# A change to a kernel

A Trainium2 kernel in Tile for eight cores. Each change is traced through the code before it is run; then its result is given, and at the end why.

## The inputs

From the reference program:

~~~python
kernel_name = 'mk_recurrent_d1_jaxref_r8_89405d'
_drawn_inputs = setup_float32
def setup_float32(seed: int=0):
    np.random.seed(seed)
    _w = jnp.asarray
    def _L0_attn_setup():
        import jax, jax.numpy as jnp
        import numpy as np
        D = 128
        H = 16
        DH = D // H
        key = jax.random.key(0)
        ks = jax.random.split(key, 7)
        s = 0.02
        return {'z': jax.random.normal(ks[0], (8, 128, D), dtype=jnp.float32), 'ln_w': jnp.ones((D,), dtype=jnp.float32), 'ln_b': jnp.zeros((D,), dtype=jnp.float32), 'W_qkv': jax.random.normal(ks[1], (D, 3 * D), dtype=jnp.float32) * s, 'b_qkv': jnp.zeros((3 * D,), dtype=jnp.float32), 'W_proj': jax.random.normal(ks[2], (D, D), dtype=jnp.float32) * s, 'b_proj': jnp.zeros((D,), dtype=jnp.float32)}
    _L0_attn_in = _L0_attn_setup()
    def _L0_ffn_setup():
        import jax, jax.numpy as jnp
        import numpy as np
        from jax import lax
        D = 128
        H = 512
        E = 8
        TOPK = 2
        key = jax.random.key(0)
        ks = jax.random.split(key, 7)
        s = 0.02
        return {'x': jax.random.normal(ks[0], (2, 256, D), dtype=jnp.float32), 'W1': jax.random.normal(ks[1], (E, D, H), dtype=jnp.float32) * s, 'b1': jnp.zeros((E, H), dtype=jnp.float32), 'W2': jax.random.normal(ks[2], (E, H, D), dtype=jnp.float32) * s, 'b2': jnp.zeros((E, D), dtype=jnp.float32), 'Wr': jax.random.normal(ks[3], (D, E), dtype=jnp.float32) * s, 'br': jnp.zeros((E,), dtype=jnp.float32)}
    _L0_ffn_in = _L0_ffn_setup()
    _d = {'L0_attn_z': _L0_attn_in['z'], 'L0_attn_ln_w': _L0_attn_in['ln_w'], 'L0_attn_ln_b': _L0_attn_in['ln_b'], 'L0_attn_W_qkv': _L0_attn_in['W_qkv'], 'L0_attn_b_qkv': _L0_attn_in['b_qkv'], 'L0_attn_W_proj': _L0_attn_in['W_proj'], 'L0_attn_b_proj': _L0_attn_in['b_proj'], 'L0_ffn_W1': _L0_ffn_in['W1'], 'L0_ffn_b1': _L0_ffn_in['b1'], 'L0_ffn_W2': _L0_ffn_in['W2'], 'L0_ffn_b2': _L0_ffn_in['b2'], 'L0_ffn_Wr': _L0_ffn_in['Wr'], 'L0_ffn_br': _L0_ffn_in['br']}
    _x0 = _d['L0_attn_z']
    _d['L0_attn_z'] = jax.random.normal(jax.random.fold_in(jax.random.key(0), 1), (4, 1024, 128), dtype=_x0.dtype)
    del _x0
    return _d
def setup_float32(seed=0):
    import zlib
    import numpy as np
    out = dict(_drawn_inputs(seed))
    spreads = {'L0_attn_ln_w': (1.0, 0.6),
     'L0_attn_ln_b': (0.0, 0.8),
     'L0_attn_b_qkv': (0.0, 0.8),
     'L0_attn_b_proj': (0.0, 0.8),
     'L0_ffn_b1': (0.0, 0.8),
     'L0_ffn_b2': (0.0, 0.1),
     'L0_ffn_br': (0.0, 0.1)}
    factors = {'L0_attn_W_qkv': 8.0, 'L0_attn_W_proj': 8.0, 'L0_ffn_W1': 2.961, 'L0_ffn_W2': 2.671}
    for name, (base, spread) in spreads.items():
        noise = np.random.default_rng([zlib.crc32(name.encode()), seed]).standard_normal(out[name].shape)
        drawn = base * np.exp(spread * noise) if base else spread * noise
        out[name] = jnp.asarray(drawn.astype(out[name].dtype))
    for name, factor in factors.items():
        out[name] = (out[name] * factor).astype(out[name].dtype)
    return out
def setup_inputs():
    return {k: jnp.asarray(v).astype(jnp.bfloat16) for k, v in setup_float32(0).items()}
~~~

## The kernel

This version passes the check below. Parts that the changes do not touch are left out, as marked.

~~~python
import math
from contextlib import ExitStack
import concourse.bass as bass
import concourse.tile as tile
from concourse import mybir
from concourse.libnrt import (
    PhysicalAddress,
    get_dma_mask_from_physical,
    logical_to_physical_core_id,
)
FP32 = mybir.dt.float32
BF16 = mybir.dt.bfloat16
# ... lines 13 to 16 left out
AX = mybir.AxisListType
P = 128
D = 128
H = 16
DH = 8
E = 8
HID = 512
EPS = 1e-5
LOG2E = 1.4426950408889634
QSCALE = 128.0 * LOG2E / math.sqrt(DH)
EXP_SCALE = math.log(2.0) / 128.0
EXP_STEPS = (0, 43, 85)
EXP_W = (331 / 1024, 259.5 / 1024, 206 / 1024)
EXP_BIAS = 127 * 128
DEN_LO = 1e-30
DEN_HI = 1e30
def input_shard_spec():
    return {"L0_attn_z": (("core_a", "core_b"), None, None)}
def kernel(tc, ins, outs):
# ... lines 36 to 50 stand in the diff
    xall = const.tile([P, 8, D], BF16, name="xall")
    w1raw = const.tile([P, E, HID], BF16, name="w1raw")
    w1last = const.tile([P, E, HID], BF16, name="w1last")
    w1 = const.tile([P, E, HID], BF16, name="w1")
    w2 = const.tile([P, E, 4, D], BF16, name="w2")
    wqkv = const.tile([P, 3 * D], BF16, name="wqkv")
    wp = const.tile([P, D], BF16, name="wp")
    wr = const.tile([P, E], BF16, name="wr")
    b2 = const.tile([E, D], BF16, name="b2")
# ... lines 60 to 62 left out
    bqk = const.tile([1, 2 * D], BF16, name="bqk")
    bpb = const.tile([P, D], BF16, name="bpb")
    brb = const.tile([P, E], BF16, name="brb")
    W1 = ins["L0_ffn_W1"]
    W2 = ins["L0_ffn_W2"]
    row = lambda ap: ap.rearrange("(o c) -> o c", o=1)
    col = lambda ap: ap.rearrange("(p o) -> p o", o=1)
    nc.sync.dma_start(out=xall[:, 0:4, :], in_=z[0, bass.ds(off_own, 512), :].rearrange("(p n) d -> p n d", n=4))
    nc.sync.dma_start(out=xall[:, 4:8, :], in_=z[0, bass.ds(off_oth, 512), :].rearrange("(p n) d -> p n d", n=4))
    def load_w1(eng, e0, e1):
# ... lines 73 to 198 stand in the diff
    wts = const.tile([P, 4, E], FP32, name="wts")
    wtb = const.tile([P, 4, E], BF16, name="wtb")
    wT = const.tile([E, 512], BF16, name="wT")
    yacc = const.tile([P, 4, D], FP32, name="yacc")
    qp = const.tile([P, 4, 2, 512], BF16, name="qp")
    kp = const.tile([P, 4, 1024], BF16, name="kp")
    w1v = w1[:].rearrange("p e (h c) -> p e c h", c=4)
    def zn_half(hf):
        tp = transpose4(zp, hf * 4)
        nc.vector.tensor_scalar(out=znT[:, hf * 512:(hf + 1) * 512], in0=tp[:], scalar1=lnw32[:, 0:1],
                                scalar2=lnw32[:, 1:2], op0=ALU.mult, op1=ALU.add)
    def router():
        rps = psA.tile([P, 5, E], FP32, name="rps", tag="av")
        for n in range(4):
# ... lines 213 to 224 stand in the diff
        msk = work.tile([P, 4, E], FP32, name="msk", tag="msk")
        nc.vector.tensor_tensor(out=msk[:], in0=lg[:], in1=top8[:, :, 1:2].broadcast_to([P, 4, E]), op=ALU.is_ge)
        nc.vector.tensor_sub(lg[:], lg[:], top8[:, :, 0:1].broadcast_to([P, 4, E]))
        th = work.tile([P, 4, E], FP32, name="th", tag="th")
        nc.scalar.activation(th[:], lg[:], ACT.Tanh, scale=0.5)
        dn = work.tile([P, 4, E], FP32, name="dn", tag="dn")
        nc.vector.tensor_scalar(out=dn[:], in0=th[:], scalar1=-1.0, scalar2=1.0, op0=ALU.mult, op1=ALU.add)
        nc.vector.reciprocal(dn[:], dn[:])
        nc.vector.scalar_tensor_tensor(out=lg[:], in0=th[:], scalar=1.0, in1=dn[:], op0=ALU.add, op1=ALU.mult)
        nc.vector.tensor_mul(lg[:], lg[:], msk[:])
        rsum = work.tile([P, 4], FP32, name="rsum", tag="rsum")
        nc.vector.tensor_reduce(out=rsum[:], in_=lg[:], axis=AX.X, op=ALU.add)
        nc.vector.reciprocal(rsum[:], rsum[:])
        nc.vector.tensor_mul(wts[:], lg[:], rsum[:].rearrange("p (n o) -> p n o", o=1).broadcast_to([P, 4, E]))
        nc.vector.tensor_copy(wtb[:], wts[:])
        tp2 = psA.tile([E, 512], BF16, name="tp2", tag="av")
        for n in range(4):
            nc.tensor.transpose(tp2[:, n * P:(n + 1) * P], wtb[:, n, :], ident)
        nc.vector.tensor_copy(wT[:], tp2[:])
        yps = psA.tile([P, 4, D], FP32, name="yps", tag="av")
        for n in range(4):
            nc.tensor.matmul(yps[:, n, :], lhsT=wT[:, n * P:(n + 1) * P], rhs=b2[:], start=(n == 0), stop=True,
                             skip_group_check=True)
        nc.vector.tensor_copy(yacc[:], yps[:])
    def qk_bias():
        bcol_ps = psA.tile([P, 8], FP32, name="bcol_ps", tag="av")
        for i, (bp_) in enumerate((bqp, bkp)):
            for g in range(4):
                nc.tensor.matmul(bcol_ps[:, i * 4 + g:i * 4 + g + 1], lhsT=bp_[:, g].rearrange("p j r -> p (j r)"),
                                 rhs=one[:], start=True, stop=True)
        nc.vector.tensor_copy(bcol[:], bcol_ps[:])
    class Gelu:
        def __init__(self, e, cp, hts):
            self.e, self.cp, self.hts = e, cp, hts
        def fill(self):
            self.ps = psS.tile([P, 1024], FP32, name="hp", tag="S")
            for ci in range(2):
                c = self.cp * 2 + ci
                sl = self.ps[:, ci * 512:(ci + 1) * 512]
                nc.tensor.matmul(sl, lhsT=w1v[:, self.e, c, :], rhs=xnT[:], start=True, stop=True)
        def act(self):
            ht = htp.tile([P, 1024], BF16, name="ht", tag="ht")
            nc.scalar.activation(ht[:], self.ps[:], ACT.Gelu)
            self.hts[self.cp] = ht
        def use(self):
            if self.cp == 0:
                return
            e, hts = self.e, self.hts
            yps = psA.tile([P, 4, D], FP32, name="yps", tag="av")
            for n in range(4):
                for c in range(4):
                    nc.tensor.matmul(yps[:, n, :],
# ... lines 277 to 285 stand in the diff
        def fill(self):
            self.ps = psS.tile([P, 1024], FP32, name="kps", tag="S")
            for i in range(2):
                nc.tensor.matmul(self.ps[:, i * 512:(i + 1) * 512], lhsT=wkp[:, self.g].rearrange("p j r -> p (j r)"),
                                 rhs=znT[:, i * 512:(i + 1) * 512], start=True, stop=True)
        def act(self):
            nc.vector.tensor_scalar(out=kp[:, self.g, :], in0=self.ps[:], scalar1=bcol[:, 4 + self.g:5 + self.g],
# ... lines 293 to 311 stand in the diff
            for c in range(8):
                nc.tensor.matmul(self.ps[:, c * P:(c + 1) * P], lhsT=znT[:, c * P:(c + 1) * P],
                                 rhs=wqkv[:, 256:384], start=(c % 4 == 0), stop=True, skip_group_check=True)
# ... lines 315 to 328 stand in the diff
        def jobs(self, qb, on_dve=()):
            return [ExpJob(self, qb, g, cp, hp, (g * 8 + cp * 2 + hp) in on_dve)
                    for g in range(4) for cp in range(4) for hp in range(2)]
    class ExpJob:
        def __init__(self, att, qb, g, cp, hp, dve):
            self.att, self.qb, self.g, self.cp, self.hp, self.dve = att, qb, g, cp, hp, dve
            self.lag = 3 if dve else 0
        def fill(self):
            self.ps = psS.tile([P, 2, 2, 256], FP32, name="S", tag="S")
            for ci in range(2):
                c = self.cp * 2 + ci
                for jj in range(2):
                    r = 64 * jj
                    nc.tensor.matmul(self.ps[:, jj, ci, :], lhsT=kp[r:r + 64, self.g, c * P:(c + 1) * P],
                                     rhs=self.att.qt[r:r + 64, self.g, self.hp, self.qb * 256:(self.qb + 1) * 256],
                                     start=True, stop=True)
        def act(self):
            if self.dve:
                u = utp.tile([P, 3, 2, 2, 256], I16, name="u", tag="u")
                nc.vector.tensor_scalar(out=u[:, 0], in0=self.ps[:], scalar1=EXP_BIAS, scalar2=0.0, op0=ALU.add,
                                        op1=ALU.max)
# ... lines 350 to 356 stand in the diff
                self.terms = [(vaug, pt)]
        def use(self):
            att, cp, hp, g = self.att, self.cp, self.hp, self.g
            key = (self.qb, g)
            start = key not in att.av
            if start:
                att.av[key] = psA.tile([P, 2, 256], FP32, name="av", tag="av")
                att.left[key] = 8
            av = att.av[key]
            for t, (v, p) in enumerate(self.terms):
                for jj in range(2):
                    h = g * 4 + jj * 2 + hp
                    for ci in range(2):
                        r = 32 * (jj * 2 + ci)
                        nc.tensor.matmul(av[r:r + 32, hp, :], lhsT=v[:, cp * 2 + ci, h, :], rhs=p[:, jj, ci, :],
# ... lines 372 to 396 stand in the diff
        for k in range(min(3, n)):
            jobs[k].fill()
        for k in range(0, n + 6, 2):
            for m in (k, k + 1):
# ... lines 401 to 409 stand in the diff
        assert not late
    class Do:
        def __init__(self, *fns):
            self.fns = fns
        def fill(self):
            pass
        def act(self):
            pass
        def use(self):
            for f in self.fns:
                f()
# ... lines 421 to 498 stand in the diff
            for g in range(4):
                for j in range(4):
                    r = 32 * j
                    sp = psS.tile([P, 1024], FP32, name="sp", tag="S")
                    for i in range(2):
                        nc.tensor.matmul(sp[:, i * 512:(i + 1) * 512], lhsT=qp[r:r + 8, g, j % 2, n * P:(n + 1) * P],
                                         rhs=kp[r:r + 8, g, i * 512:(i + 1) * 512], start=True, stop=True)
                    mx = work.tile([P, 1], FP32, name="mx", tag="mx")
                    nc.vector.tensor_reduce(out=mx[:], in_=sp[:], axis=AX.X, op=ALU.max)
                    nc.vector.tensor_scalar(out=smax[:, n, g, r + 8:r + 9], in0=mx[:], scalar1=-1.0, scalar2=None,
                                            op0=ALU.mult)
        for g in range(4):
            tp = psA.tile([P, 512], BF16, name="tp", tag="av")
            for n in range(4):
                nc.tensor.transpose(tp[:, n * P:(n + 1) * P], smax[:, n, g, :], ident)
# ... lines 514 to 543 stand in the diff
~~~

## The check

Each version is built for the chip and then run in the instruction-level simulator with its race detector on. The run must end, and the outputs must be finite and agree with the reference within bounds. A version can fail by a data race, a semaphore race, a deadlock, NaN or inf, wrong values, a read of memory that it has not written, or a refusal by the build. The simulator fills memory that was never written with NaN and refuses most reads of bytes that still belong to an earlier tile. Tile gives a tile its slot at its first write; tiles of one tag take their slots in the order in which the code first writes them, while other ready work may be reordered; a deadlock over slots is found when the kernel is built.

## Change 1, to the kernel above

~~~diff
--- before.py
+++ after.py
@@ -36,15 +36,19 @@
     nc = tc.nc
     out = outs[0]
     z = ins["L0_attn_z"]
+    ET = mybir.EngineType
     pid = nc.sync.partition_id()
     half = nc.sync.snap(pid % 2)
     off_own = half * 512
     off_oth = 512 - half * 512
     ctx = ExitStack()
+    order_ctx = ExitStack()
+    order_ctx.enter_context(tc.manual_schedule(engines={ET.PE, ET.Activation, ET.DVE, ET.Pool}))
     const = ctx.enter_context(tc.tile_pool(name="const", bufs=1))
     work = ctx.enter_context(tc.tile_pool(name="work", bufs=2))
     ptp = ctx.enter_context(tc.tile_pool(name="ptp", bufs=6))
     utp = ctx.enter_context(tc.tile_pool(name="utp", bufs=4))
+    ywp = ctx.enter_context(tc.tile_pool(name="ywp", bufs=4))
     htp = ctx.enter_context(tc.tile_pool(name="htp", bufs=6))
     psS = ctx.enter_context(tc.tile_pool(name="psS", bufs=3, space=bass.MemoryType.PSUM))
     psA = ctx.enter_context(tc.tile_pool(name="psA", bufs=2, space=bass.MemoryType.PSUM))
@@ -73,126 +77,124 @@
         eng.dma_start(out=w1raw[:, e0:e1, :], in_=W1[e0:e1].rearrange("e d h -> d e h"))
         eng.dma_start(out=w1last[0:127, e0:e1, :],
                       in_=W1[e0:e1, 127, :].rearrange("(o e) h -> o e h", o=1).broadcast_to([127, e1 - e0, HID]))
-    load_w1(nc.scalar, 0, 2)
-    nc.scalar.dma_start(out=w1[127:128], in_=ins["L0_ffn_b1"].rearrange("(o e) h -> o e h", o=1))
+    nc.scalar.preload_act_table(ACT.Sqrt)
     nc.scalar.dma_start(out=lnw[:], in_=col(ins["L0_attn_ln_w"]))
     nc.scalar.dma_start(out=lnb[:], in_=col(ins["L0_attn_ln_b"]))
+    load_w1(nc.scalar, 0, 2)
+    nc.sync.dma_start(out=w1[127:128], in_=ins["L0_ffn_b1"].rearrange("(o e) h -> o e h", o=1))
     nc.sync.dma_start(out=wqkv[:], in_=ins["L0_attn_W_qkv"][:, :])
     nc.sync.dma_start(out=wr[:], in_=ins["L0_ffn_Wr"][:, :])
+    nc.sync.dma_start(out=bqk[:], in_=row(ins["L0_attn_b_qkv"][0:2 * D]))
     nc.sync.dma_start(out=brb[:], in_=row(ins["L0_ffn_br"]).broadcast_to([P, E]))
-    nc.sync.dma_start(out=bqk[:], in_=row(ins["L0_attn_b_qkv"][0:2 * D]))
     load_w1(nc.sync, 2, 5)
     nc.sync.dma_start(out=w2[:, 0:4], in_=W2[0:4].rearrange("e (p c) d -> p e c d", c=4))
+    nc.sync.dma_start(out=b2[:], in_=ins["L0_ffn_b2"][:, :])
     load_w1(nc.sync, 5, 8)
-    nc.sync.dma_start(out=b2[:], in_=ins["L0_ffn_b2"][:, :])
     nc.sync.dma_start(out=w2[:, 4:8], in_=W2[4:8].rearrange("e (p c) d -> p e c d", c=4))
     nc.sync.dma_start(out=wp[:], in_=ins["L0_attn_W_proj"][:, :])
     nc.sync.dma_start(out=bv[:], in_=col(ins["L0_attn_b_qkv"][2 * D:3 * D]))
     nc.sync.dma_start(out=bpb[:], in_=row(ins["L0_attn_b_proj"]).broadcast_to([P, D]))
-    identf = const.tile([P, 64], FP32, name="identf")
-    ident = identf[:].bitcast(BF16)
-    nc.gpsimd.memset(identf[:], 0.0)
+    def zeros(shape, name):
+        n = math.prod(shape[1:])
+        t = const.tile([shape[0], n // 2], FP32, name=name)
+        nc.gpsimd.memset(t[:], 0.0)
+        return t[:].bitcast(BF16)
+    warm = const.tile([P, 512], BF16, name="warm")
+    nc.vector.memset(warm[:], 0.0)
+    ident = zeros([P, P], "ident")
     nc.gpsimd.affine_select(out=ident, in_=ident, compare_op=ALU.not_equal, fill=1.0,
                             base=0, pattern=[[-1, P]], channel_multiplier=1)
-    wqpf = const.tile([P, 256], FP32, name="wqpf")
-    wkpf = const.tile([P, 256], FP32, name="wkpf")
-    nc.gpsimd.memset(wqpf[:], 0.0)
-    nc.gpsimd.memset(wkpf[:], 0.0)
-    wqp = wqpf[:].bitcast(BF16).rearrange("p (g j r) -> p g j r", g=4, j=4)
-    wkp = wkpf[:].bitcast(BF16).rearrange("p (g j r) -> p g j r", g=4, j=4)
-    bqp = const.tile([1, 4, 4, 32], BF16, name="bqp")
-    bkp = const.tile([1, 4, 4, 32], BF16, name="bkp")
-    nc.gpsimd.memset(bqp[:], 0.0)
-    nc.gpsimd.memset(bkp[:], 0.0)
+    xn = const.tile([P, 4, D], BF16, name="xn")
+    nc.gpsimd.memset(xn[:, :, 127:128], 1.0)
+    mhalf = const.tile([P, 4], FP32, name="mhalf")
+    nc.gpsimd.memset(mhalf[:], -0.5)
+    wqp = zeros([P, 512], "wqp").rearrange("p (g j r) -> p g j r", g=4, j=4)
+    wkp = zeros([P, 512], "wkp").rearrange("p (g j r) -> p g j r", g=4, j=4)
+    bqp = zeros([1, 512], "bqp").rearrange("p (g j r) -> p g j r", g=4, j=4)
+    bkp = zeros([1, 512], "bkp").rearrange("p (g j r) -> p g j r", g=4, j=4)
     nc.gpsimd.memset(bkp[:, :, :, 8:9], 1.0)
     one = const.tile([1, 1], BF16, name="one")
     nc.gpsimd.memset(one[:], 1.0)
     onesb = const.tile([P, P], BF16, name="onesb")
     nc.gpsimd.memset(onesb[:], 1.0)
-    nc.gpsimd.tensor_copy(wqp[:, :, :, 0:8], wqkv[:, 0:128].rearrange("p (g j r) -> p g j r", g=4, j=4))
-    nc.gpsimd.tensor_copy(wkp[:, :, :, 0:8], wqkv[:, 128:256].rearrange("p (g j r) -> p g j r", g=4, j=4))
-    nc.gpsimd.tensor_copy(bqp[:, :, :, 0:8], bqk[:, 0:128].rearrange("p (g j r) -> p g j r", g=4, j=4))
-    nc.gpsimd.tensor_copy(bkp[:, :, :, 0:8], bqk[:, 128:256].rearrange("p (g j r) -> p g j r", g=4, j=4))
-    vaugs = []
-    for i, w in enumerate((1.0,) + EXP_W):
-        vaugf = const.tile([P, 8 * H * 16], FP32, name=f"vaugf{i}")
-        va = vaugf[:].bitcast(BF16).rearrange("p (c h r) -> p c h r", c=8, h=H)
-        vaugs.append((vaugf, va))
-    vaug = vaugs[0][1]
-    nc.gpsimd.memset(vaugs[0][0][:], 0.0)
-    nc.gpsimd.memset(vaug[:, :, :, 8:9], 1.0)
-    self_ = const.tile([P, 64], FP32, name="self_")
-    sel = self_[:].bitcast(BF16)
-    nc.gpsimd.memset(self_[:], 0.0)
+    sel = zeros([P, P], "sel")
     for j in range(4):
         nc.gpsimd.memset(sel[32 * j:32 * j + 8, 32 * j + 8:32 * j + 9], -0.5)
     qmask = const.tile([P, 2], FP32, name="qmask")
     nc.gpsimd.memset(qmask[:], 0.0)
     for j in range(4):
-        nc.gpsimd.memset(qmask[32 * j:32 * j + 32, j % 2:j % 2 + 1], QSCALE)
+        nc.gpsimd.memset(qmask[32 * j:32 * j + 32, j % 2:j % 2 + 1], 1.0)
     sel18 = const.tile([P, 2, 9], BF16, name="sel18")
     idq = ident.rearrange("p (jj ci r) -> p jj ci r", jj=2, ci=2)
     nc.gpsimd.tensor_add(sel18[:], idq[:, :, 0, 0:9], idq[:, :, 1, 0:9])
-    xn = const.tile([P, 4, D], BF16, name="xn")
+    vaugs = [zeros([P, 8 * H * 32], "vaug0").rearrange("p (c h r) -> p c h r", c=8, h=H)]
+    vaug = vaugs[0]
+    nc.gpsimd.memset(vaug[:, :, :, 8:9], 1.0)
     zp = const.tile([P, 8, D], BF16, name="zp")
     xnT = const.tile([P, 512], BF16, name="xnT")
     xT = const.tile([P, 512], BF16, name="xT")
     znT = const.tile([P, 1024], BF16, name="znT")
     lnw32 = const.tile([P, 2], FP32, name="lnw32")
     rst = const.tile([P, 2, 8], FP32, name="rst")
-    mean = const.tile([P, 8], FP32, name="mean")
-    def ln_stats(hf):
-        bn = work.tile([P, 4, 6], FP32, name="bn", tag="bn")
-        for n in range(4):
-            nc.vector.bn_stats(out=bn[:, n, :], in_=xall[:, hf * 4 + n, :])
-        m = mean[:, hf * 4:hf * 4 + 4]
-        dif = work.tile([P, 4], FP32, name="dif", tag="dif")
-        m2 = work.tile([P, 4], FP32, name="m2", tag="m2")
-        var = work.tile([P, 4], FP32, name="var", tag="var")
-        vv = work.tile([P, 2, 4], FP32, name="vv", tag="vv")
-        nc.vector.tensor_sub(dif[:], bn[:, :, 1], bn[:, :, 4])
-        nc.vector.tensor_add(m2[:], bn[:, :, 2], bn[:, :, 5])
-        nc.vector.scalar_tensor_tensor(out=dif[:], in0=dif[:], scalar=0.25, in1=dif[:], op0=ALU.mult, op1=ALU.mult)
-        nc.vector.scalar_tensor_tensor(out=var[:], in0=m2[:], scalar=1.0 / D, in1=dif[:], op0=ALU.mult, op1=ALU.add)
-        nc.vector.tensor_scalar(out=vv[:, 0, :], in0=var[:], scalar1=EPS, scalar2=None, op0=ALU.add)
-        nc.vector.tensor_scalar(out=vv[:, 1, :], in0=var[:], scalar1=1.0 + EPS, scalar2=EPS * EPS, op0=ALU.mult,
-                                op1=ALU.add)
-        sq = work.tile([P, 2, 4], FP32, name="sq", tag="sq")
-        nc.scalar.activation(sq[:], vv[:], ACT.Sqrt)
-        nc.vector.tensor_add(m, bn[:, :, 1], bn[:, :, 4])
-        nc.vector.tensor_scalar(out=m, in0=m, scalar1=0.5, scalar2=None, op0=ALU.mult)
-        return sq
-    def ln_recip(hf, sq):
-        nc.vector.reciprocal(rst[:, :, hf * 4:hf * 4 + 4], sq[:])
-    nc.gpsimd.memset(xn[:, :, 127:128], 1.0)
+    mv = const.tile([P, 8, 2], FP32, name="mv")
+    vv = const.tile([P, 2, 8], FP32, name="vv")
+    mean = mv[:, :, 0]
+    bn = const.tile([P, 8, 6], FP32, name="bn")
+    sq = const.tile([P, 2, 4], FP32, name="sq")
+    def stats(n0, n1):
+        for n in range(n0, n1):
+            nc.vector.bn_stats(out=bn[:, n, :], in_=xall[:, n, :])
+    def aggr(n0, n1):
+        for n in range(n0, n1):
+            nc.vector.bn_aggr(out=mv[:, n, :], in_=bn[:, n, :])
+        nc.vector.tensor_scalar(out=vv[:, 0, n0:n1], in0=mv[:, n0:n1, 1], scalar1=EPS, scalar2=None, op0=ALU.add)
+        nc.vector.tensor_scalar(out=vv[:, 1, n0:n1], in0=mv[:, n0:n1, 1], scalar1=1.0 + EPS, scalar2=EPS * EPS,
+                                op0=ALU.mult, op1=ALU.add)
     def w1_less_last(eng, e0, e1):
         eng.tensor_sub(w1[0:127, e0:e1, :], w1raw[0:127, e0:e1, :], w1last[0:127, e0:e1, :])
-    def apply(dst, i, n):
-        nc.vector.tensor_scalar(out=dst[:, n, :], in0=xall[:, n, :], scalar1=mean[:, n:n + 1],
-                                scalar2=rst[:, i, n:n + 1], op0=ALU.subtract, op1=ALU.mult)
+    def apply(n):
+        nc.vector.tensor_scalar(out=zp[:, n, :], in0=xall[:, n, :], scalar1=mv[:, n, 0:1],
+                                scalar2=rst[:, 1, n:n + 1], op0=ALU.subtract, op1=ALU.mult)
     def transpose4(src, n0):
         tp = psA.tile([P, 512], BF16, name="tp", tag="av")
         for n in range(4):
             nc.tensor.transpose(tp[:, n * P:(n + 1) * P], src[:, n0 + n, :], ident)
         return tp
-    sq0 = ln_stats(0)
-    ln_recip(0, sq0)
+    def warm_up(n):
+        ps = psS.tile([P, 512], FP32, name="wps", tag="S")
+        for _ in range(n):
+            nc.tensor.matmul(ps[:], lhsT=warm[:, 0:P], rhs=warm[:], start=True, stop=True)
+    warm_up(6)
+    tpx = transpose4(xall, 0)
+    warm_up(7)
+    stats(0, 4)
+    aggr(0, 4)
+    nc.scalar.activation(sq[:], vv[:, :, 0:4], ACT.Sqrt)
+    nc.scalar.preload_act_table(ACT.Gelu)
+    stats(4, 6)
+    nc.vector.reciprocal(rst[:, :, 0:4], sq[:])
     for n in range(4):
-        nc.vector.tensor_scalar(out=xn[:, n, 0:127], in0=xall[:, n, 0:127], scalar1=mean[:, n:n + 1],
+        nc.vector.tensor_scalar(out=xn[:, n, 0:127], in0=xall[:, n, 0:127], scalar1=mv[:, n, 0:1],
                                 scalar2=rst[:, 0, n:n + 1], op0=ALU.subtract, op1=ALU.mult)
+    tp = transpose4(xn, 0)
     w1_less_last(nc.vector, 0, 1)
-    for e in range(1, E):
-        w1_less_last(nc.gpsimd, e, e + 1)
-    sq1 = ln_stats(1)
-    tp = transpose4(xn, 0)
     nc.vector.tensor_copy(xnT[:], tp[:])
-    tpx = transpose4(xall, 0)
-    ln_recip(1, sq1)
+    stats(6, 8)
+    aggr(4, 8)
+    nc.gpsimd.tensor_tensor(out=rst[:, 1, 4:8], in0=vv[:, 1, 4:8], in1=mhalf[:], op=ALU.pow)
     for n in range(4):
-        apply(zp, 1, n)
-    nc.vector.tensor_copy(xT[:], tpx[:])
+        apply(n)
     nc.vector.tensor_copy(lnw32[:, 0:1], lnw[:])
     nc.vector.tensor_copy(lnw32[:, 1:2], lnb[:])
+    w1_less_last(nc.vector, 1, 2)
+    for e in range(2, E):
+        w1_less_last(nc.gpsimd, e, e + 1)
+    nc.gpsimd.tensor_copy(wqp[:, :, :, 0:8], wqkv[:, 0:128].rearrange("p (g j r) -> p g j r", g=4, j=4))
+    nc.gpsimd.tensor_copy(wkp[:, :, :, 0:8], wqkv[:, 128:256].rearrange("p (g j r) -> p g j r", g=4, j=4))
+    nc.gpsimd.tensor_copy(bqp[:, :, :, 0:8], bqk[:, 0:128].rearrange("p (g j r) -> p g j r", g=4, j=4))
+    nc.gpsimd.tensor_copy(bkp[:, :, :, 0:8], bqk[:, 128:256].rearrange("p (g j r) -> p g j r", g=4, j=4))
+    for i in range(len(EXP_W)):
+        vaugs.append(zeros([P, 8 * H * 32], f"vaug{i + 1}").rearrange("p (c h r) -> p c h r", c=8, h=H))
     bcol = const.tile([P, 8], FP32, name="bcol")
     swr = const.tile([P, E], FP32, name="swr")
     lg = const.tile([P, 4, E], FP32, name="lg")
@@ -213,12 +215,12 @@
             nc.tensor.matmul(rps[:, n, :], lhsT=xT[:, n * P:(n + 1) * P], rhs=wr[:], start=True, stop=True)
         nc.tensor.matmul(rps[:, 4, :], lhsT=onesb[:], rhs=wr[:], start=True, stop=True)
         nc.vector.tensor_copy(swr[:], rps[:, 4, :])
-        for n in range(4):
-            nc.vector.tensor_scalar(out=lg[:, n, :], in0=swr[:], scalar1=mean[:, n:n + 1], scalar2=None, op0=ALU.mult)
+        per_tok = lambda ap: ap.broadcast_to([P, 4, E])
+        per_exp = lambda t: t[:].rearrange("p (o e) -> p o e", o=1).broadcast_to([P, 4, E])
+        nc.vector.tensor_mul(lg[:], per_exp(swr), per_tok(mv[:, 0:4, 0:1]))
         nc.vector.tensor_sub(lg[:], rps[:, 0:4, :], lg[:])
-        for n in range(4):
-            nc.vector.scalar_tensor_tensor(out=lg[:, n, :], in0=lg[:, n, :], scalar=rst[:, 0, n:n + 1], in1=brb[:],
-                                           op0=ALU.mult, op1=ALU.add)
+        nc.vector.tensor_mul(lg[:], lg[:], per_tok(rst[:, 0, 0:4].rearrange("p (n o) -> p n o", o=1)))
+        nc.vector.tensor_add(lg[:], lg[:], per_exp(brb))
         top8 = work.tile([P, 4, 8], FP32, name="top8", tag="top8")
         for n in range(4):
             nc.vector.max(out=top8[:, n, :], in_=lg[:, n, :])
@@ -277,9 +279,9 @@
                                      lhsT=hts[c // 2][:, (c % 2) * 512 + n * P:(c % 2) * 512 + (n + 1) * P],
                                      rhs=w2[:, e, c, :], start=(n == 0 and c == 0), stop=(c == 3),
                                      skip_group_check=True)
-            for n in range(4):
-                nc.vector.scalar_tensor_tensor(out=yacc[:, n, :], in0=yps[:, n, :], scalar=wts[:, n, e:e + 1],
-                                               in1=yacc[:, n, :], op0=ALU.mult, op1=ALU.add)
+            yw = ywp.tile([P, 4, D], FP32, name="yw", tag="yw")
+            nc.vector.tensor_mul(yw[:], yps[:], wts[:, :, e:e + 1].broadcast_to([P, 4, D]))
+            nc.gpsimd.tensor_add(yacc[:], yacc[:], yw[:])
     class KJob:
         def __init__(self, g):
             self.g = g
@@ -293,19 +295,35 @@
                                     scalar2=None, op0=ALU.add)
         def use(self):
             pass
-    class QJob(KJob):
+    class QJob:
+        def __init__(self, g0):
+            self.g0 = g0
         def fill(self):
             self.ps = psS.tile([P, 1024], FP32, name="qps", tag="S")
-            nc.tensor.matmul(self.ps[:, 0:512], lhsT=wqp[:, self.g].rearrange("p j r -> p (j r)"), rhs=znT[:, 0:512],
-                             start=True, stop=False, skip_group_check=True)
-        def act(self):
-            g, ps = self.g, self.ps
-            qs = work.tile([P, 512], BF16, name="qs", tag="qs")
-            nc.scalar.activation(qs[:], ps[:, 0:512], ACT.Square, bias=bcol[:, g:g + 1])
-            nc.tensor.matmul(ps[:, 0:512], lhsT=sel, rhs=qs[:], start=False, stop=True, skip_group_check=True)
-            for hp in range(2):
-                nc.vector.tensor_scalar(out=qp[:, g, hp, :], in0=ps[:, 0:512], scalar1=bcol[:, g:g + 1],
-                                        scalar2=qmask[:, hp:hp + 1], op0=ALU.add, op1=ALU.mult)
+            for i in range(2):
+                nc.tensor.matmul(self.ps[:, i * 512:(i + 1) * 512],
+                                 lhsT=wqp[:, self.g0 + i].rearrange("p j r -> p (j r)"), rhs=znT[:, 0:512],
+                                 start=True, stop=False, skip_group_check=True)
+        def act(self):
+            self.qs = []
+            for i in range(2):
+                g = self.g0 + i
+                qs = work.tile([P, 512], BF16, name="qs", tag="qs")
+                nc.scalar.activation(qs[:], self.ps[:, i * 512:(i + 1) * 512], ACT.Square, bias=bcol[:, g:g + 1])
+                self.qs.append(qs)
+        def post(self):
+            for i in range(2):
+                g = self.g0 + i
+                sl = self.ps[:, i * 512:(i + 1) * 512]
+                nc.tensor.matmul(sl, lhsT=sel, rhs=self.qs[i][:], start=False, stop=True, skip_group_check=True)
+                qf = work.tile([P, 512], BF16, name="qf", tag="qf")
+                nc.vector.tensor_scalar(out=qf[:], in0=sl, scalar1=bcol[:, g:g + 1], scalar2=QSCALE,
+                                        op0=ALU.add, op1=ALU.mult)
+                for hp in range(2):
+                    nc.gpsimd.tensor_scalar(out=qp[:, g, hp, :], in0=qf[:], scalar1=qmask[:, hp:hp + 1], scalar2=1.0,
+                                            op0=ALU.mult, op1=ALU.mult)
+        def use(self):
+            pass
     class VJob:
         def fill(self):
             self.ps = psS.tile([P, 1024], FP32, name="vps", tag="S")
@@ -315,14 +333,13 @@
         def act(self):
             nc.vector.tensor_copy(vaug[:, :, :, 0:8], self.ps[:].rearrange("p (c h r) -> p c h r", c=8, h=H))
             for i, w in enumerate(EXP_W):
-                nc.gpsimd.memset(vaugs[i + 1][0][:], 0.0)
-                nc.gpsimd.tensor_scalar(out=vaugs[i + 1][1][:, :, :, 0:9], in0=vaug[:, :, :, 0:9], scalar1=w, scalar2=1.0,
+                nc.gpsimd.tensor_scalar(out=vaugs[i + 1][:, :, :, 0:9], in0=vaug[:, :, :, 0:9], scalar1=w, scalar2=1.0,
                                         op0=ALU.mult, op1=ALU.mult)
         def use(self):
             pass
     class Att:
-        def __init__(self, qt, dst):
-            self.qt, self.dst = qt, dst
+        def __init__(self, qt, rden):
+            self.qt, self.rden = qt, rden
             self.av = {}
             self.left = {}
             self.ot = const.tile([P, 4, 2, 256], BF16, name="ot", tag="ot")
@@ -350,7 +367,7 @@
                 for i in range(1, 3):
                     nc.vector.tensor_scalar(out=u[:, i], in0=u[:, 0], scalar1=float(EXP_STEPS[i]), scalar2=None,
                                             op0=ALU.add)
-                self.terms = [(vaugs[i + 1][1], u[:, i].bitcast(BF16)) for i in range(3)]
+                self.terms = [(vaugs[i + 1], u[:, i].bitcast(BF16)) for i in range(3)]
             else:
                 pt = ptp.tile([P, 2, 2, 256], BF16, name="pt", tag="pt")
                 nc.scalar.activation(pt[:], self.ps[:], ACT.Exp, scale=EXP_SCALE)
@@ -372,25 +389,58 @@
                                          start=(start and t == 0), stop=True, skip_group_check=True)
             att.left[key] -= 1
             if att.left[key] == 0:
-                nc.vector.tensor_copy(att.ot[:, g], av[:])
+                if self.qb == 1 and g == 3:
+                    nc.scalar.copy(att.ot[:, g, 0], av[:, 0])
+                    nc.vector.tensor_copy(att.ot[:, g, 1], av[:, 1])
+                else:
+                    nc.vector.tensor_copy(att.ot[:, g], av[:])
     class SumJob:
         def __init__(self, att, qb):
             self.att, self.qb = att, qb
-        def fill(self):
+            self.started = False
+        def alloc(self):
             self.ps = psS.tile([P, 2, H, 9], FP32, name="os", tag="S")
-            first = True
+        def sums(self, gs):
             for n in range(2):
-                for g in range(4):
+                for g in gs:
                     for hp in range(2):
                         nc.tensor.matmul(self.ps[:, n, g * 4 + hp:g * 4 + hp + 3:2, :],
                                          lhsT=self.att.ot[:, g, hp, n * P:(n + 1) * P],
-                                         rhs=sel18[:].rearrange("p h r -> p (h r)"), start=first, stop=True,
+                                         rhs=sel18[:].rearrange("p h r -> p (h r)"), start=not self.started, stop=True,
                                          skip_group_check=True)
-                        first = False
-        def act(self):
-            nc.vector.tensor_copy(self.att.dst[:, self.qb * 2:self.qb * 2 + 2], self.ps[:])
+                        self.started = True
+        def fill(self):
+            self.alloc()
+            self.sums(range(4))
+        def act(self):
+            rd = self.att.rden
+            n0 = self.qb * 2
+            nc.vector.reciprocal(rd[:, n0:n0 + 2, :], self.ps[:, :, :, 8])
+            self.on = work.tile([P, 2, D], BF16, name="on", tag="on")
+            for n in range(2):
+                nc.vector.tensor_tensor(out=self.on[:, n].rearrange("p (h r) -> p h r", h=H), in0=self.ps[:, n, :, 0:8],
+                                        in1=rd[:, n0 + n].rearrange("p (h o) -> p h o", o=1).broadcast_to([P, H, 8]),
+                                        op=ALU.mult)
         def use(self):
             pass
+        def turn(self):
+            self.tp = psA.tile([P, 256], BF16, name="tp", tag="av")
+            self.onT = work.tile([P, 256], BF16, name="onT", tag="onT")
+            for n in range(2):
+                nc.tensor.transpose(self.tp[:, n * P:(n + 1) * P], self.on[:, n, :], ident)
+        def project(self, eng):
+            for n in range(2):
+                sl = slice(n * P, (n + 1) * P)
+                (nc.scalar.copy if eng == "act" else nc.vector.tensor_copy)(self.onT[:, sl], self.tp[:, sl])
+            self.fps = psA.tile([P, 2, D], FP32, name="fps", tag="av")
+            for n in range(2):
+                nc.tensor.matmul(self.fps[:, n, :], lhsT=self.onT[:, n * P:(n + 1) * P], rhs=wp[:], start=(n == 0),
+                                 stop=True, skip_group_check=True)
+        def combine(self):
+            tmp = work.tile([P, 2, D], FP32, name="tmp", tag="tmp")
+            s = slice(self.qb * 2, self.qb * 2 + 2)
+            nc.vector.tensor_mul(tmp[:], self.fps[:], gate[:, s])
+            nc.vector.tensor_add(mine[:, s], tmp[:], base[:, s])
     def run(jobs):
         n = len(jobs)
         late = []
@@ -401,9 +451,11 @@
                 if m < n:
                     jobs[m].act()
                     late.append((m + getattr(jobs[m], "lag", 0), jobs[m]))
-            for m in (k + 3, k + 4):
-                if m < n:
-                    jobs[m].fill()
+            for m in (k, k + 1):
+                if m < n and hasattr(jobs[m], "post"):
+                    jobs[m].post()
+                if m + 3 < n:
+                    jobs[m + 3].fill()
             for m, job in [x for x in late if x[0] <= k]:
                 job.use()
             late = [x for x in late if x[0] > k]
@@ -421,78 +473,70 @@
     crow = const.tile([P, D], FP32, name="crow")
     gate = const.tile([P, 4, D], FP32, name="gate")
     base = const.tile([P, 4, D], FP32, name="base")
-    def gate_base():
+    nm = const.tile([P, 4], FP32, name="nm")
+    mine = const.tile([P, 4, D], BF16, name="mine")
+    def make_crow():
         cps = psA.tile([P, D], FP32, name="cps", tag="av")
         nc.tensor.matmul(cps[:], lhsT=bv[:].broadcast_to([P, P]), rhs=wp[:], start=True, stop=True)
         nc.vector.tensor_add(crow[:], cps[:], bpb[:])
+    def make_gate():
         nc.scalar.activation(gate[:], yacc[:], ACT.Tanh, scale=0.5)
-        nc.vector.scalar_tensor_tensor(out=gate[:], in0=gate[:], scalar=1.0, in1=yacc[:], op0=ALU.add, op1=ALU.mult)
-        nc.vector.tensor_scalar(out=gate[:], in0=gate[:], scalar1=0.5, scalar2=None, op0=ALU.mult)
-        for n in range(4):
-            nc.vector.tensor_scalar(out=base[:, n, :], in0=xall[:, n, :], scalar1=mean[:, n:n + 1],
-                                    scalar2=rst[:, 0, n:n + 1], op0=ALU.subtract, op1=ALU.mult)
-            nc.vector.tensor_add(base[:, n, :], base[:, n, :], crow[:])
-        nc.vector.tensor_mul(base[:], base[:], gate[:])
-        nc.vector.tensor_add(base[:], base[:], xall[:, 0:4, :])
-    osum = const.tile([P, 4, H, 9], FP32, name="osum")
-    mine = const.tile([P, 4, D], BF16, name="mine")
-    def finish(dst, qb):
-        s = slice(qb * 2, qb * 2 + 2)
-        rden = work.tile([P, 2, H], FP32, name="rden", tag="rden")
-        on = work.tile([P, 2, D], BF16, name="on", tag="on")
-        onT = work.tile([P, 256], BF16, name="onT", tag="onT")
-        tmp = work.tile([P, 2, D], FP32, name="tmp", tag="tmp")
-        nc.vector.reciprocal(rden[:], dst[:, s, :, 8])
-        nc.vector.tensor_tensor(out=on[:].rearrange("p n (h r) -> p n h r", h=H), in0=dst[:, s, :, 0:8],
-                                in1=rden[:].rearrange("p n (h o) -> p n h o", o=1).broadcast_to([P, 2, H, 8]),
-                                op=ALU.mult)
-        tp = psA.tile([P, 256], BF16, name="tp", tag="av")
-        for n in range(2):
-            nc.tensor.transpose(tp[:, n * P:(n + 1) * P], on[:, n, :], ident)
-        nc.vector.tensor_copy(onT[:], tp[:])
-        fps = psA.tile([P, 2, D], FP32, name="fps", tag="av")
-        for n in range(2):
-            nc.tensor.matmul(fps[:, n, :], lhsT=onT[:, n * P:(n + 1) * P], rhs=wp[:], start=(n == 0), stop=True,
-                             skip_group_check=True)
-        nc.vector.tensor_mul(tmp[:], fps[:], gate[:, s])
-        nc.vector.tensor_add(mine[:, s], tmp[:], base[:, s])
-    att = Att(qp, osum)
+        nc.gpsimd.tensor_scalar(out=gate[:], in0=gate[:], scalar1=0.5, scalar2=0.5, op0=ALU.mult, op1=ALU.add)
+        nc.gpsimd.tensor_mul(gate[:], gate[:], yacc[:])
+        nc.vector.scalar_tensor_tensor(out=nm[:], in0=mv[:, 0:4, 0], scalar=-1.0, in1=rst[:, 0, 0:4], op0=ALU.mult,
+                                       op1=ALU.mult)
+        for n in range(4):
+            nc.gpsimd.tensor_scalar(out=base[:, n, :], in0=xall[:, n, :], scalar1=rst[:, 0, n:n + 1],
+                                    scalar2=nm[:, n:n + 1], op0=ALU.mult, op1=ALU.add)
+        nc.gpsimd.tensor_add(base[:], base[:], crow[:].rearrange("p (o d) -> p o d", o=1).broadcast_to([P, 4, D]))
+        nc.gpsimd.tensor_mul(base[:], base[:], gate[:])
+        nc.gpsimd.tensor_add(base[:], base[:], xall[:, 0:4, :])
+    rden = const.tile([P, 4, H], FP32, name="rden")
+    att = Att(qp, rden)
     gelus = [Gelu(e, cp, hts) for e, hts in enumerate([{} for _ in range(E)]) for cp in range(2)]
-    zn_half(0)
-    for n in range(4, 8):
-        apply(zp, 1, n)
-    zn_half(1)
-    qk_bias()
-    order = gelus[0:1] + [Do(router)] + gelus[1:4] + [VJob()] + gelus[4:6]
-    for g in range(4):
-        order += [KJob(g), gelus[6 + g * 2], QJob(g), gelus[7 + g * 2]]
-    order += gelus[14:]
-    on_dve = [k for k in range(32) if k % 3 == 2]
+    def zn0():
+        nc.vector.tensor_copy(xT[:], tpx[:])
+        zn_half(0)
+    def zn1():
+        for n in range(4, 8):
+            apply(n)
+        zn_half(1)
+        qk_bias()
+    order = [gelus[0], Do(zn0), gelus[1], Do(zn1), gelus[2], Do(router), gelus[3], gelus[4], VJob(), gelus[5], KJob(0),
+             gelus[6], gelus[7], QJob(0), gelus[8], gelus[9], KJob(1), gelus[10], KJob(2), gelus[11], QJob(2),
+             gelus[12], gelus[13], KJob(3), gelus[14], gelus[15], Do(make_crow)]
+    on_dve = [k for k in range(32) if k % 10 in (2, 5, 8)]
     e0 = att.jobs(0, on_dve)
     e1 = att.jobs(1, on_dve)
-    order += e0[:6] + [Do(gate_base)] + e0[6:]
-    order += e1[:9] + [SumJob(att, 0)] + e1[9:13] + [Do(lambda: finish(osum, 0))] + e1[13:]
+    s0 = SumJob(att, 0)
+    s1 = SumJob(att, 1)
+    order += e0[:3] + [Do(make_gate)] + e0[3:]
+    order += e1[:8] + [s0] + e1[8:10] + [Do(s0.turn)] + e1[10:12] + [Do(lambda: s0.project("dve"))]
+    order += e1[12:13] + [Do(s0.combine)] + e1[13:30] + [Do(s1.alloc, lambda: s1.sums(range(3)))] + e1[30:]
     run(order)
-    run([SumJob(att, 1)])
-    finish(osum, 1)
-    bad = const.tile([P, 1], FP32, name="bad")
-    ok = const.tile([P, 4, H], FP32, name="ok")
-    ok2 = const.tile([P, 4, H], FP32, name="ok2")
-    nc.vector.tensor_scalar(out=ok[:], in0=osum[:, :, :, 8], scalar1=DEN_LO, scalar2=None, op0=ALU.is_ge)
-    nc.vector.tensor_scalar(out=ok2[:], in0=osum[:, :, :, 8], scalar1=DEN_HI, scalar2=None, op0=ALU.is_le)
-    nc.vector.tensor_mul(ok[:], ok[:], ok2[:])
-    nc.vector.tensor_reduce(out=bad[:], in_=ok[:].rearrange("p n h -> p (n h)"), axis=AX.X, op=ALU.min)
+    s1.sums([3])
+    s1.act()
+    s1.turn()
+    s1.project("act")
+    ok = const.tile([P, 4 * H], FP32, name="ok")
+    rsmall = rden[:].rearrange("p n h -> p (n h)")
+    nbadp = const.tile([P, 1], FP32, name="nbadp")
+    nc.vector.tensor_scalar(out=ok[:], in0=rsmall, scalar1=1.0 / DEN_HI, scalar2=None, op0=ALU.is_ge)
+    nc.vector.scalar_tensor_tensor(out=ok[:], in0=rsmall, scalar=1.0 / DEN_LO, in1=ok[:], op0=ALU.is_le, op1=ALU.mult)
+    nc.vector.tensor_reduce(out=nbadp[:], in_=ok[:], axis=AX.X, op=ALU.min)
     badb = const.tile([P, 1], BF16, name="badb")
-    nc.vector.tensor_scalar(out=badb[:], in0=bad[:], scalar1=-1.0, scalar2=1.0, op0=ALU.mult, op1=ALU.add)
-    bps = psA.tile([1, 1], FP32, name="bps", tag="av")
+    nc.vector.tensor_scalar(out=badb[:], in0=nbadp[:], scalar1=-1.0, scalar2=1.0, op0=ALU.mult, op1=ALU.add)
+    bps = psS.tile([1, 1], FP32, name="bps", tag="S")
     nc.tensor.matmul(bps[:], lhsT=badb[:], rhs=onesb[:, 0:1], start=True, stop=True)
+    s1.combine()
     badi = const.tile([1, 1], I32, name="badi")
     nc.vector.tensor_copy(badi[:], bps[:])
-    nbad = nc.values_load(badi[:], min_val=0, max_val=P)
+    order_ctx.close()
+    nbad = nc.values_load(badi[:], engines=[ET.PE, ET.Activation, ET.DVE], min_val=0, max_val=P)
     with tc.If(nbad != 0):
         smax = const.tile([P, 4, 4, P], BF16, name="smax")
         qm = const.tile([P, 4, 2, 512], BF16, name="qm")
-        osum2 = const.tile([P, 4, H, 9], FP32, name="osum2")
+        rden2 = const.tile([P, 4, H], FP32, name="rden2")
         nc.vector.memset(smax[:], 0.0)
         nc.vector.memset(qm[:], 0.0)
         for n in range(4):
@@ -514,30 +558,37 @@
             for j in range(4):
                 nc.vector.tensor_copy(qm[32 * j:32 * j + 32, g, j % 2], tp[32 * j:32 * j + 32])
                 nc.vector.tensor_copy(qm[32 * j:32 * j + 8, g, j % 2], qp[32 * j:32 * j + 8, g, j % 2])
-        att2 = Att(qm, osum2)
+        att2 = Att(qm, rden2)
         for qb in range(2):
             run(att2.jobs(qb))
-            run([SumJob(att2, qb)])
-            finish(osum2, qb)
-    every = const.tile([P, 7, 4, D], BF16, name="every")
-    with tc.collective(replica_groups=[list(range(8))], shared_outs=[every[:]], sems=1) as cc:
-        for arm in tc.SwitchCoreId([mybir.EngineType.Pool], n=256):
+            s2 = SumJob(att2, qb)
+            s2.fill()
+            s2.act()
+            s2.turn()
+            s2.project("dve")
+            s2.combine()
+    every = [const.tile([P, 7, 2, D], BF16, name=f"every{i}") for i in range(2)]
+    with tc.collective(replica_groups=[list(range(8))], shared_outs=[e[:] for e in every], sems=2) as cc:
+        for arm in tc.SwitchCoreId([ET.Pool], n=256):
             r = arm.logical % 8
             phys = logical_to_physical_core_id(arm.logical - r, arm.node_id_4, trn_type="TRN2")
             pa = PhysicalAddress.from_phys(phys)
             if r == 0:
-                cc.wait_entry_barrier(synchronizes=[every[:]])
-                cc.wait_inc(cc.sems[0], 7 * 8, acquire=[every[:]])
+                cc.wait_entry_barrier(synchronizes=[e[:] for e in every])
+                for i in range(2):
+                    cc.wait_inc(cc.sems[i], 7 * 8, acquire=[every[i][:]])
             else:
                 mask = get_dma_mask_from_physical(arm.pa.phys, phys)
                 m8 = 0
                 for b in range(16):
                     if mask >> b & 1 and bin(m8).count("1") < 8:
                         m8 |= 1 << b
-                cc.remote_dma(every[:, r - 1], mine[:], remote_sem=cc.sems[0], pid=pa.pnc, routing_id=pa.rid,
-                              dma_engine_mask=m8)
+                for i in range(2):
+                    cc.remote_dma(every[i][:, r - 1], mine[:, 2 * i:2 * i + 2], remote_sem=cc.sems[i], pid=pa.pnc,
+                                  routing_id=pa.rid, dma_engine_mask=m8)
     ov = out.rearrange("b s d -> (b s) d").rearrange("(r p n) d -> p r n d", r=8, p=P, n=4)
     with tc.If(nc.sync.snap(pid) == 0):
         nc.sync.dma_start(out=ov[:, 0], in_=mine[:])
-        nc.sync.dma_start(out=ov[:, 1:8], in_=every[:])
+        for i in range(2):
+            nc.sync.dma_start(out=ov[:, 1:8, 2 * i:2 * i + 2], in_=every[i][:])
     ctx.close()
~~~

### Trace

1. The diff, hunk by hunk.
 - Setup: `manual_schedule` over PE, Activation, DVE and Pool; new pool `ywp` (4 slots of [P,4,D] FP32, 2 KiB each).
 - Loads and preamble: DMA order changes. `zeros` replaces separate memsets. `warm`, `mhalf`, `mv`, `vv`, `bn` and `sq` become const tiles. `tpx` takes a psA slot (tag "av") early, and `warm_up` uses psS tag "S". LayerNorm of half 1 uses a Pool `pow`.
 - Router: per-token loops become broadcasts over `lg`.
 - `Gelu.use`: `yw` on DVE from `yps` and `wts`, then a Pool add into `yacc`.
 - `QJob`: two groups per job, and a `post` phase.
 - `VJob`: the memsets move to the preamble.
 - `SumJob`: `alloc`, `sums`, `turn`, `project`, `combine`; `rden` replaces `osum`.
 - `run`: calls `post`, and fills at `m + 3`.
 - Tail: a new `order`, the `rden` test, two collective tensors on two semaphores.

2. Preamble slots. Does the early `tpx = transpose4(xall, 0)` starve psA, which has 2 slots? `tpx` takes one, `tp = transpose4(xn, 0)` takes the other, and `nc.vector.tensor_copy(xnT[:], tp[:])` reads the latter out before any further psA tile. `tpx` is read by `tensor_copy(xT[:], tpx[:])` as the first statement of `zn0`. One slot is therefore free when `zn_half(0)` asks. No cycle here.

3. Statistics. `mv[:, n, 0:1]` and `vv` for n 0 to 3 are written by `aggr(0, 4)` before `Sqrt`, and `rst[:, :, 0:4]` is written from `sq` before `xn` is formed. `rst[:, 1, 4:8]` is written by the Pool `pow` from `vv[:, 1, 4:8]` after `aggr(4, 8)`; its operands are SBUF, as the Trainium skill's PSUM page requires of GpSimd. `rst[:, 0, 4:8]` is never written. Is it read? The gate, router and `nm` use `rst[:, 0, 0:4]` and `rst[:, 0, n:n + 1]` with n below 4, and `apply` uses row 1. Closed.

4. `w1`. Expert 0 is subtracted on DVE in the preamble, expert 1 on DVE, 2 to 7 on Pool, all before `run` in the text. Row 127 comes from the `L0_ffn_b1` DMA. Every expert has its writer before its `fill`.

5. The new order, by index: 0 `gelus[0]`, 1 `Do(zn0)`, 2 `gelus[1]`, 3 `Do(zn1)`, 4 `gelus[2]`, 5 `Do(router)`, 6 `gelus[3]`, 7 `gelus[4]`, 8 `VJob`. The old order had `gelus[0]`, `Do(router)`, `gelus[1]`. Question: does every consumer of the router's results still come after it?

6. What the router writes: `nc.vector.tensor_mul(wts[:], lg[:], ...)` and, last, `nc.vector.tensor_copy(yacc[:], yps[:])`. No other printed line writes `wts`, and apart from `Gelu.use` none writes `yacc`. Both are const tiles, declared without a memset.

7. What `Gelu.use` reads: `nc.vector.tensor_mul(yw[:], yps[:], wts[:, :, e:e + 1].broadcast_to([P, 4, D]))`, then `nc.gpsimd.tensor_add(yacc[:], yacc[:], yw[:])`. It returns early only for `self.cp == 0`. The list comprehension runs `for cp in range(2)` inside the experts, so `gelus[0]` is (e 0, cp 0) and `gelus[1]` is (e 0, cp 1). The latter does the read.

8. `run` by hand. First fills: jobs 0, 1, 2.
 - k=0: `act` of 0 and 1; `late` holds (0, gelu 0) and (1, zn0). Fills 3 and 4. Uses with `x[0] <= 0`: gelu 0, which returns.
 - k=2: `act` of 2 and 3; `late` holds (1, zn0), (2, gelu 1), (3, zn1). Fills 5 and 6. Uses with `x[0] <= 2`: zn0, then gelu 1.
 - k=4: `act` of 4 and 5; uses (3, zn1) and (4, gelu 2, cp 0, returns). The router waits at 5.
 - k=6: uses (5, router), then (6, gelu 3).
 `gelus[1].use()` therefore runs two rounds before `router()`.

9. Can a lag save it? `late.append((m + getattr(jobs[m], "lag", 0), jobs[m]))` looks for `lag`; only `ExpJob` sets one. `Gelu` has no such attribute, so its key is 2. The test `x[0] <= k` passes at k=2.

10. Can the scheduler save it? Dependencies follow the traced order, so a read traced before the only write does not wait for it; it would be the write that waits for the read. With manual order on DVE, that multiply stands ahead of the router's DVE work anyway. So `wts[:, :, 0:1]` is read with no writer before it, and `yacc` is then read on Pool likewise. Had the values been harmless, the router's later copy would also overwrite `yacc` and drop expert 0. The finding stands on every schedule.

11. Remaining job slots, briefly. `QJob` leaves its accumulation open until `post`, which runs in the same `run` round after `act`; its two halves of 512 FP32 are separate 2 KiB banks, so the `start=True` of one does not clear the other's bits (the Trainium skill's PSUM page puts the zero region at one bank). `qs` tag has 2 slots and two are live until `post`: enough.

12. `s0.turn` holds one psA slot beside the av tile of group 1; `project` copies `tp` out before `fps` is first written. Two slots suffice. `s1.alloc` comes at e1[30] when all further jobs have been filled or fit the other two psS slots. `sums(range(3))` reads groups 0 to 2 of `ot`, whose last uses lie before. No deadlock shows.

13. `gate` on Pool reads `yacc`, `xall`, `rst`, `nm`, `crow`, all SBUF; `make_crow` stands before `make_gate`. The `rden` test works on finite reciprocals. In the collective, seven senders each target `every[i][:, r - 1]` with `remote_sem=cc.sems[i]`, and the wait of 7 * 8 per semaphore matches `m8` with eight engines. Nothing earlier than step 10 appears.

14. Weighing. The single certain fault is at the first expert's accumulate: `wts` and `yacc` are read before the router, their only initialiser, has run. It comes near the start of the job list and precedes every later part. The forecast is a read of never-written memory; the NaN fill that could follow in `yw` would be the next symptom, and the lost expert-0 term only a later one.

Verdict before the run: it reads memory that it has not written, or goes out of bounds (chance of passing: 3 in 100).

### Result

The version read memory that it had not written, or went out of bounds.

~~~text
concourse.bass_interp.WorkerFailure: Worker process crashed during simulation: 1 (exit code 1), 2 (exit code 1), 3 (exit code 1), 4 (exit code 1), 5 (exit code 1), 6 (exit code 1), 7 (exit code 1), 8 (exit code 1)
Worker 1 raised RuntimeError: Attempt to read data for sbuf tensor znT_203 (id: 38) accessed memory that's uninitialized
(The other workers' errors are in this exception's `raised`, and on stderr.)
~~~

## Trying a fix

The message names `znT`, read before being written. `VJob` is job 8. Round k=4 fills jobs 7 and 8 before running that round's uses, and only then runs `zn1`, job 3. `VJob.fill` reads all 1024 columns, but `zn0` wrote only 0 to 511; `zn_half(1)` is traced later, so nothing makes the matmul wait. The change's new `order` line sets this off. The same line runs `gelus[1].use()` at k=2, before `router` at k=6 writes `wts` and `yacc`, as steps 8 to 10 found; the message does not name those tiles. A repair must supply `zn1` a round before any whole-`znT` fill, and `router` before `gelus[1].use()`. Reordering the jobs does both, whereas a memset would hide wrong values.

~~~diff
--- before.py
+++ after.py
@@ -503,5 +503,5 @@
         zn_half(1)
         qk_bias()
-    order = [gelus[0], Do(zn0), gelus[1], Do(zn1), gelus[2], Do(router), gelus[3], gelus[4], VJob(), gelus[5], KJob(0),
+    order = [gelus[0], Do(zn0), Do(router), gelus[1], Do(zn1), gelus[2], gelus[3], gelus[4], gelus[5], VJob(), KJob(0),
              gelus[6], gelus[7], QJob(0), gelus[8], gelus[9], KJob(1), gelus[10], KJob(2), gelus[11], QJob(2),
              gelus[12], gelus[13], KJob(3), gelus[14], gelus[15], Do(make_crow)]
~~~

`zn0` and `router` now run at k=2, `gelus[1].use()` and `zn1` at k=4, and `VJob` and `KJob(0)`, jobs 9 and 10, fill at k=6. Both early reads are closed. The three psS slots still rotate after each `act`, and `router` finds psA free once `zn0` has read `tpx`. Jobs from 10 on keep their indices. The risk is a later fault in the rewritten tail or collective that this one hid. Chance of passing: 76 in 100.

The patched version passed the check.

The run confirms that the reordered `order` line removes the early read and that the rest then passes in the simulator; it was not run on a chip. The patch cures the fault. The new order gives up only `gelus[1]`, `zn1` and `gelus[2]` ahead of `router`, and `VJob` ahead of `gelus[5]`; `gelus[1]` still stands between `zn0` and `zn1`. "Must supply `zn1` a round before" is too strict: each round of `run` calls `act` before it fills, so a call there would also do. No run tested the `router` move alone.

## Why change 1 failed

The rule comes from the code: in `run`, a consumer's fill has to be traced after its writer, since a read traced first gets no dependency on a later write. A `Do` acts only in `use`, at the end of a round, while fills run three jobs ahead. The same rule covers `wts` and `yacc`, whose writer has to be traced before the first accumulate. The old kernel called `zn_half(1)` before `run` and put `router` ahead of `gelus[1]`. On a chip, TensorE would likewise read stale bytes into V.

The trace in hindsight. The trace reached the outcome by a wrong first cause. Steps 7 to 10 found `wts` and `yacc` read before `router()`, which is true by the code and is mended in the patched version too, but the message names `znT`. Step 8 stopped short: its k=4 line lists no fills, though `VJob` is filled there. Step 14 is false in "The single certain fault", which omits `VJob.fill`, equally certain; its "precedes every later part" holds for the traced order only. Step 13's "Nothing earlier than step 10 appears" likewise holds for the traced order only, since the simulator stopped at `znT`. Why the DVE read of `wts` did not raise first is not shown. Closings in steps 2, 3, 4, 11 and 12 agree with the printed lines.

To carry over. When preparation calls move into a software-pipelined job list, list for each round the fills as well as the uses, and check that each buffer's writer is called before the `fill`, `act` or `use` that reads it, counting that fills run three jobs ahead.
